# A change to a kernel

A Trainium2 kernel in Tile. Each change is traced through the code before it is run; then its result is given, and at the end why.

## The kernel

This version passes the check below. Parts that the changes do not touch are left out, as marked.

~~~python
from contextlib import ExitStack
import concourse.bass as bass
import concourse.tile as tile
from concourse import bass_isa, mybir
from concourse.bass import ds
from concourse.masks import make_identity
from concourse._compat import with_exitstack
F32 = mybir.dt.float32
BF16 = mybir.dt.bfloat16
I32 = mybir.dt.int32
AF = mybir.ActivationFunctionType
ALU = mybir.AluOpType
AX = mybir.AxisListType
PSUM = bass.MemoryType.PSUM
DRAM = bass.MemoryType.DRAM
DVE = mybir.EngineType.DVE
SP = mybir.EngineType.SP
P = 128
NREL = 10
EMB = 16
RS = 32
WN = 12
KW = NREL * WN
WIDE = (17, 25, 33, 40, 48)
WZ = WIDE[-1]
SPREAD = 64
G = 16
QB = 4
GB = 6
OB = 6
GQ = 8
AHEAD = 2
BEHIND = 2
LAND = 2
DB = 8
Q = 32
L = 40
CT = 128
YB = 512
RN = 2 * YB
RW = RN + WZ
RT = 11
KSEEN = (1, 17)
READY = 5
LOW = 1 << 13
OFF = 80
W = 128
GT = 125
EPS = 1e-5
FAR = 1 << 20
@with_exitstack
def rgcn_resnorm_kernel(ctx: ExitStack, tc: tile.TileContext, x, src, dst, attr, w_rel1, root1, b1,
                        w_rel2, root2, b2, out):
    nc = tc.nc
    N, C = x.shape
    E = src.shape[0]
    D = attr.shape[1]
    CE = CT * P
    NT = -(-E // P)
    NCH = -(-NT // CT)
    parts = [(t, min(QB, NT - t)) for t in range(0, NT, QB)]
    NPT = len(parts)
    CP = CT // QB
    NPAD = N + W
    starts = list(range(0, N - YB - 2 * P, YB))
    starts += list(range(starts[-1] + YB, N, P))
    NBLK = len(starts)
    def done_after(k):
        if k == NBLK - 1:
            return NT
        f = starts[k + 1] / N
        t = int((E * f + 5 * (E * f * (1 - f)) ** 0.5) / P) + 2
        if t >= NT:
            return NT
        return min(a + n for a, n in parts if a + n >= t)
    HALF = NT * P - E
    STEP = P * N // E
# ... lines 78 to 81 left out
    def finished_in(k):
        return -(-done_after(k) // QB) - 1 + BEHIND
    K0, K1 = KSEEN
    NR = (NT - QB * (finished_in(K0) + READY)) // RT
    T0 = NT - RT * NR
    ER = RT * P
# ... lines 88 to 95 left out
    def table_of(t):
        e = max(i for i, (_, r) in enumerate(epochs) if T0 + RT * r <= t)
        return e % 2
    room, groups, slots = {}, [], 0
    for k, a, b in rows_of:
        f = starts[k + 1] / N
        cap = min(ER, int(ER * (1 - f) + 5 * (ER * f * (1 - f)) ** 0.5) + 1)
        cuts = [(a, b, cap)] if b < NR else [(a, b - 1, cap), (b - 1, b, cap)]
        for a, b, cap in cuts:
            if b == NR:
                cap += -(slots + cap) % P
            groups.append((a, b, cap, slots))
            for r in range(a, b):
                room[r] = (slots, cap)
                slots += cap
    assert slots % P == 0 and all(cap <= ER for _, _, cap, _ in groups)
    NT2 = slots // P
    row_of_slot = [r for r in range(NR) for _ in range(room[r][1])]
    def floor_of(t):
        return starts[sum(done_after(k) <= t for k in range(NBLK - 1))]
    def bounds(t):
        return max(0, t * STEP - OFF, floor_of(t)), min(N - 1, t * STEP + OFF)
    def bounds2(u):
        a, b = row_of_slot[u * P], row_of_slot[u * P + P - 1]
        return STEP * (T0 + RT * a) - OFF, min(N - 1, STEP * (T0 + RT * (b + 1)) + OFF)
    def width2(u):
        r = row_of_slot[u * P + P - 1]
        f = 1 - starts[max(k for k, a in epochs if a <= r) + 1] / N
        return min(w for w in WIDE if w >= 11.6 / f + 1)
    const = ctx.enter_context(tc.tile_pool(name="const", bufs=1))
    dram = ctx.enter_context(tc.tile_pool(name="dram", bufs=1, space=DRAM))
    fin = ctx.enter_context(tc.tile_pool(name="fin", bufs=1))
    small = ctx.enter_context(tc.tile_pool(name="small", bufs=2))
    ps_f = ctx.enter_context(tc.tile_pool(name="ps_f", bufs=2, space=PSUM))
    hD = dram.tile([N, C], F32, name="hD")
    hT = dram.tile([C, N], F32, name="hT")
    XH = [dram.tile([N, 2 * C], F32, name=f"XH{i}") for i in range(2)]
    T2 = dram.tile([C, N], F32, name="T2")
    KD = dram.tile([1, L + NT * P + L], F32, name="KD")
    CN = dram.tile([1, NT * P], F32, name="CN")
    LA = dram.tile([1, NT2 * P], F32, name="LA")
    LK = dram.tile([1, NT2 * P], F32, name="LK")
    counts = dram.tile([RS, NPAD], F32, name="counts")
    fast = ctx.enter_context(ExitStack())
    keep = fast.enter_context(tc.tile_pool(name="keep", bufs=1))
    rows_ = fast.enter_context(tc.tile_pool(name="rows", bufs=2))
    gpool = fast.enter_context(tc.tile_pool(name="gpool", bufs=GB))
    dpool = fast.enter_context(tc.tile_pool(name="dpool", bufs=OB))
    first_layer = ExitStack()
    ps_z = first_layer.enter_context(tc.tile_pool(name="ps_z", bufs=5, space=PSUM))
    ps_c = first_layer.enter_context(tc.tile_pool(name="ps_c", bufs=1, space=PSUM))
    prep = first_layer.enter_context(tc.tile_pool(name="prep", bufs=1))
    eqp = first_layer.enter_context(tc.tile_pool(name="eqp", bufs=2))
    ident = const.tile([P, P], F32, name="ident")
    make_identity(nc, ident)
    idxE = keep.tile([P, NT], I32, name="idxE")
    keyE = keep.tile([P, NT], F32, name="keyE")
    wE = keep.tile([P, NT], F32, name="wE")
    seenE = keep.tile([P, NT - T0], F32, name="seenE")
    cc = keep.tile([P, 2, NREL, RW], F32, name="cc")
    def chunk_rows(c):
        return min(CT, NT - c * CT)
    def rows_from(to, a, c, left, n):
        p = chunk_rows(c)
        last = c == NCH - 1
        full = p - 1 if last else p
        nc.sync.dma_start(to[:full, :n], bass.AP(a.tensor, a.offset + c * CE - left, [[P, full], [1, n]]))
        if last:
            m = n
            nc.sync.dma_start(to[full:p, :m], bass.AP(a.tensor, a.offset + E - P - left, [[P, 1], [1, m]]))
    behind = mybir.DependencyInfo(mybir.DependencyClass.NoSync, mybir.DependencyReason.SCHED_ONLY)
    first_index = None
    def early(c, ins):
        if c < 1:
            tc.keep_in_program_order(ins)
            if first_index:
                tc.add_manual_dep(ins.ins, first_index.ins.name, behind, reason="the first gather waits for it")
        return ins
    def later(ins):
        for f in ahead:
            tc.add_manual_dep(ins.ins, f.ins.name, behind, reason="the first counts wait for it")
    def turned(t, c, shift=0):
        t0 = max(0, c * CT - shift)
        p = c * CT + chunk_rows(c) - t0
        p = min(p, CT - shift if c == 0 else CT) if c < NCH - 1 else p
        pt = ps_f.tile([P, YB], F32, name="pf")
        nc.tensor.transpose(pt[:, :p], t[:p], ident[:p, :p])
        return pt, t0, p
    def to_edges(to, at, c):
        pt, t0, p = at
        return early(c, nc.vector.tensor_copy(to[:, t0:t0 + p], pt[:, :p]))
    def sources_in(c):
        p = chunk_rows(c)
        s_i = prep.tile([P, P], I32, name="s_i")
        rows_from(s_i, src, c, 0, P)
        return s_i
    def sources_turned(c, s_i):
        p = chunk_rows(c)
        s_f = prep.tile([P, P], F32, name="s_f")
        early(c, nc.vector.tensor_copy(s_f[:p], s_i[:p]))
        return turned(s_f, c)
    def sources(c):
        return to_edges(idxE, sources_turned(c, sources_in(c)), c)
    ahead = []
    first_index = sources(0)
    columns = const.tile([P, W], F32, name="columns")
    nc.gpsimd.iota(columns, pattern=[[1, W]], base=0, channel_multiplier=0,
                   allow_small_or_imprecise_dtypes=True)
    iota = columns
    pads = const.tile([P, L + 1], I32, name="pads")
    nc.gpsimd.iota(pads, pattern=[[1, L + 1]], base=FAR, channel_multiplier=0)
    lane = const.tile([P, P], F32, name="lane")
    nc.gpsimd.iota(lane, pattern=[[1, P]], base=0, channel_multiplier=P,
                   allow_small_or_imprecise_dtypes=True)
    even = keep.tile([NCH, CT], F32, name="even")
    nc.gpsimd.iota(even, pattern=[[STEP, CT]], base=0, channel_multiplier=STEP * CT,
                   allow_small_or_imprecise_dtypes=True)
    wide = keep.tile([P, NREL, WZ], F32, name="wide")
    nc.gpsimd.iota(wide, pattern=[[SPREAD, NREL], [1, WZ]], base=0, channel_multiplier=0,
                   allow_small_or_imprecise_dtypes=True)
    place = const.tile([P, 1], F32, name="place")
    nc.gpsimd.iota(place, pattern=[[0, 1]], base=0, channel_multiplier=1, allow_small_or_imprecise_dtypes=True)
    low = const.tile([P, 1], F32, name="low")
    nc.gpsimd.iota(low, pattern=[[0, 1]], base=16 * (STEP * T0 - OFF), channel_multiplier=16 * STEP * RT,
                   allow_small_or_imprecise_dtypes=True)
    riota = const.tile([P, NREL], F32, name="riota")
    nc.vector.tensor_scalar(riota, iota[:, :NREL], -1.0, float(NREL), op0=ALU.mult, op1=ALU.add)
    identb = const.tile([P, P], BF16, name="identb")
    nc.vector.tensor_copy(identb, ident)
    eps = const.tile([P, 1], F32, name="eps")
    nc.vector.memset(eps, EPS)
    own = const.tile([P, P], F32, name="own")
    first = float(chunk_rows(NCH - 1) * P) - 0.5
    nc.vector.tensor_scalar(own, lane, first + HALF, None, op0=ALU.is_gt)
    nc.vector.tensor_scalar(lane, lane, first, None, op0=ALU.is_lt)
    nc.vector.tensor_tensor(own, own, lane, op=ALU.add)
    fl = const.tile([P, 1], F32, name="fl")
    nc.vector.memset(fl, 0.0)
    negs = const.tile([1, HALF], F32, name="negs")
# ... lines 235 to 237 left out
    flag_i = const.tile([1, 1], I32, name="flag_i")
    b_i = keep.tile([NCH, CT], I32, name="b_i")
# ... lines 240 to 244 left out
    def places():
        off = keep.tile([NCH, CT], F32, name="off")
        early(0, nc.vector.tensor_tensor(off, b_i, even, op=ALU.subtract))
        b_f = keep.tile([NCH, CT], F32, name="b_f")
        lows = keep.tile([NCH, CT], F32, name="lows")
# ... lines 250 to 257 left out
        early(0, nc.vector.tensor_scalar(lows, lows, float(P), None, op0=ALU.mult))
# ... lines 259 to 267 left out
        worst = keep.tile([NCH, 1], F32, name="worst")
        nc.vector.tensor_reduce(worst, off, axis=AX.X, op=ALU.max)
        nc.vector.tensor_tensor(fl[:NCH], fl[:NCH], worst, op=ALU.max)
    seen_below = keep.tile([P, 1], F32, name="seen_below")
    rooms = keep.tile([P, 1], F32, name="rooms")
    def row_limits():
# ... lines 274 to 276 left out
        some = keep.tile([P, 1], F32, name="some")
# ... lines 278 to 286 left out
    def weights_in():
        for l, (wr, ro, bi) in enumerate(((w_rel1, root1, b1), (w_rel2, root2, b2))):
            t = const.tile([P, NREL, C], F32, name=f"w{l}")
            later(nc.sync.dma_start(t, wr.rearrange("r d o -> d r o")))
            wsb.append(t)
            t = const.tile([P, C], F32, name=f"root{l}")
            later(nc.sync.dma_start(t, ro))
            rsb.append(t)
            t = const.tile([P, 1], F32, name=f"b{l}")
            later(nc.sync.dma_start(t, bi.rearrange("(c o) -> c o", o=1)))
            bsb.append(t)
    def argmax(c, ty, v, p, n, pool, ri, top):
        early(c, nc.vector.tensor_reduce(top[:p], v, axis=AX.X, op=ALU.max))
        eq = pool.tile([P, n, NREL], F32, name="eq")
        nc.vector.tensor_tensor(eq[:p], v, top[:p, :, None].to_broadcast([p, n, NREL]), op=ALU.is_equal)
        nc.vector.tensor_tensor(eq[:p], eq[:p], ri[:p, None, :].to_broadcast([p, n, NREL]), op=ALU.mult)
        nc.vector.tensor_reduce(top[:p], eq[:p], axis=AX.X, op=ALU.max)
        nc.vector.tensor_scalar(ty, top[:p], -1.0, float(NREL), op0=ALU.mult, op1=ALU.add)
    def attributes_in(c, q):
        p = chunk_rows(c)
        n = p - 1 if c == NCH - 1 else p
        m = prep.tile([P, Q * D], F32, name=f"m{q % 2}")
        d = nc.sync.dma_start(m[:n], bass.AP(attr.tensor, attr.offset + (c * CE + q * Q) * D, [[P * D, n], [1, Q * D]]))
        if n < p:
            nc.sync.dma_start(m[n:p], bass.AP(attr.tensor, attr.offset + (E - P + q * Q) * D, [[P * D, 1], [1, Q * D]]))
        if c == 1:
            later(d)
        return m
    def types_in(c):
        p = chunk_rows(c)
        last = c == NCH - 1
        d_i = prep.tile([P, P + L + 1], I32, name="d_i")
        if last:
            nc.vector.tensor_copy(d_i[:p, P:], pads[:p])
            q = p - 1
            nc.sync.dma_start(d_i[:q], bass.AP(dst.tensor, dst.offset + c * CE, [[P, q], [1, P + L + 1]]))
            nc.sync.dma_start(d_i[q:p, :P], bass.AP(dst.tensor, dst.offset + E - P, [[P, 1], [1, P]]))
        else:
            rows_from(d_i, dst, c, 0, P + L + 1)
        return d_i, prep.tile([P, P], F32, name="ty"), [attributes_in(c, q) for q in range(2)]
    def types_part(c, got, q):
        p = chunk_rows(c)
        argmax(c, got[1][:p, q * Q:(q + 1) * Q], got[2][q][:p].rearrange("p (j d) -> p j d", d=D)[:, :, EMB:EMB + NREL],
               p, Q, prep, riota, prep.tile([P, Q], F32, name="top"))
        if q + 2 < P // Q:
            got[2].append(attributes_in(c, q + 2))
    def types_out(c, got):
        p = chunk_rows(c)
        last = c == NCH - 1
        n = p - 1 if last else p
        d_i, ty, _ = got
        d_f = prep.tile([P, P + L + 1], F32, name="d_f")
        early(c, nc.vector.tensor_copy(d_f[:p], d_i[:p]))
        k = prep.tile([P, P], F32, name="k")
        nc.vector.scalar_tensor_tensor(k[:p], d_f[:p, :P], 16.0, ty[:p], op0=ALU.mult, op1=ALU.add)
        o = L + c * CE
        nc.sync.dma_start(KD[0, o:o + n * P].rearrange("(p e) -> p e", e=P), k[:n])
        if last:
            nc.sync.dma_start(KD[:, L + E - P + HALF:L + E], k[n:p, HALF:])
        return d_f
    def keys_turned(c, got, d_f):
        p = chunk_rows(c)
        key = prep.tile([P, P], F32, name="key")
        nc.vector.tensor_scalar(key[:p], d_f[:p, :P], d_f[:p, 0:1], None, op0=ALU.subtract)
        nc.vector.scalar_tensor_tensor(key[:p], got[1][:p], float(WN), key[:p], op0=ALU.mult, op1=ALU.add)
        return turned(key, c)
    def checked(c, d_f):
        p = chunk_rows(c)
        bad = prep.tile([P, P], F32, name="bad")
        far = prep.tile([P, P], F32, name="far")
# ... lines 357 to 359 left out
        f = prep.tile([P, 2], F32, name="f")
        nc.vector.tensor_reduce(f[:p, 0:1], bad[:p], axis=AX.X, op=ALU.max)
        nc.vector.tensor_tensor(f[:p, 1:2], d_f[:p, P - 1:P], d_f[:p, 0:1], op=ALU.subtract)
        nc.vector.tensor_scalar(f[:p, 1:2], f[:p, 1:2], float(WN) - 0.5, None, op0=ALU.is_gt)
        nc.vector.tensor_reduce(f[:p, 0:1], f[:p], axis=AX.X, op=ALU.max)
        nc.vector.tensor_tensor(fl[:p], fl[:p], f[:p, 0:1], op=ALU.max)
    def window_of(c):
        t0 = max(0, c * CT - 1)
        p = min(NT, (c + 1) * CT - 1) - t0 if c < NCH - 1 else NT - t0
        return t0, p, p - 1 if c == NCH - 1 else p
    def keys_in(c):
        t0, p, n = window_of(c)
        kh = prep.tile([P, P + 2 * L], F32, name="kh")
        d = nc.sync.dma_start(kh[:n], bass.AP(KD.tensor, KD.offset + t0 * P, [[P, n], [1, P + 2 * L]]))
        if c == 0:
            ahead.append(d)
        if n < p:
            nc.sync.dma_start(kh[n:p], bass.AP(KD.tensor, KD.offset + E - P, [[P, 1], [1, P + 2 * L]]))
        return kh
    def same(c, kh, d):
        p = window_of(c)[1]
        R = P + L
        eq = eqp.tile([P, DB, R], BF16, name="eqb")
        fore = bass.AP(kh.tensor, kh.offset + d, [[kh.ap[0][0], p], [1, DB], [1, R]])
        nc.vector.tensor_tensor(eq[:p], kh[:p, None, :R].to_broadcast([p, DB, R]), fore, op=ALU.is_equal)
        return eq
    def summed_up(c, eq, d, pc):
        p = window_of(c)[1]
        R = P + L
        if d == 1:
            pc = ps_c.tile([P, 4, P], F32, name="pc")
        for k in range(0, DB, 4):
            nc.tensor.matmul(pc[:p], identb[:p, :p], eq[:p, k:k + 4, L:], start=(d + k == 1), stop=False)
            back = bass.AP(eq.tensor, eq.offset + k * R + L - d - k, [[eq.ap[0][0], p], [R - 1, 4], [1, P]])
            nc.tensor.matmul(pc[:p], identb[:p, :p], back, start=False, stop=(d + k + 3 == L))
        return pc
    def weights_turned(c, pc):
        t0, p, n = window_of(c)
        cn = prep.tile([P, P], F32, name="cn")
        wp = prep.tile([P, P], F32, name="wp")
        nc.vector.tensor_reduce(cn[:p], pc[:p].rearrange("p k e -> p e k"), axis=AX.X, op=ALU.add)
        nc.vector.tensor_scalar(cn[:p], cn[:p], 1.0, None, op0=ALU.add)
        nc.vector.reciprocal(wp[:p], cn[:p])
        if c == NCH - 1:
            nc.vector.tensor_tensor(wp[:p], wp[:p], own[:p], op=ALU.mult)
        nc.sync.dma_start(CN[0, t0 * P:(t0 + n) * P].rearrange("(p e) -> p e", e=P), cn[:n])
        if n < p:
            nc.sync.dma_start(CN[:, E - P + HALF:E], cn[n:p, HALF:])
        return turned(wp, c, 1)
    def weights_out(c, at):
        to_edges(wE, at, c)
        _, t0, p = at
        for k, r, s in rows_of:
            a, b = max(t0, T0 + RT * r), min(t0 + p, T0 + RT * s)
            if a < b:
                nc.vector.scalar_tensor_tensor(seenE[:, a - T0:b - T0], idxE[:, a:b], float(starts[k + 1]) - 0.5,
                                               wE[:, a:b], op0=ALU.is_lt, op1=ALU.mult)
# ... lines 417 to 434 left out
        at = keys_turned(c, got, d_f)
        yield 1
        checked(c, d_f)
        kh = keys_in(c)
        yield LAND - 1
        to_edges(keyE, at, c)
        pc = eq = None
# ... lines 442 to 448 left out
        at = weights_turned(c, pc)
        yield LAND
        weights_out(c, at)
    def block(k):
        n0 = starts[k]
        n = (starts + [N])[k + 1] - n0
        return n0, n, [(t, min(P, n - t * P)) for t in range(-(-n // P))]
    def rows_dma(sb, dr, k, store):
        n0, n, _ = block(k)
        full = n // P
        pairs = []
        if full:
            pairs.append((sb[:, :full], dr[n0:n0 + full * P, :].rearrange("(t p) c -> p t c", p=P)))
        if n % P:
            pairs.append((sb[:n % P, full], dr[n0 + full * P:n0 + n, :]))
        for a, b in pairs:
            nc.sync.dma_start(b, a) if store else nc.sync.dma_start(a, b)
    zero = const.tile([P, YB], F32, name="zero")
    def rows_in(k):
        last = "e" if k == NBLK - 1 else ""
        xb = fin.tile([P, len(block(k)[2]) if last else 4, C], F32, name="xb" + last)
        rows_dma(xb, x, k, False)
        return xb
    def features_in(k, l, xb):
        n0, n, subs = block(k)
        last = "e" if k == NBLK - 1 else ""
        fT = fin.tile([P, (len(subs) if last else 4) * P], F32, name="fT" + last)
        if l:
            nc.sync.dma_start(fT[:, :n], hT[:, n0:n0 + n])
            return fT
        pt = ps_f.tile([P, YB], F32, name="pf")
        for t, h in subs:
            nc.tensor.transpose(pt[:, t * P:t * P + h], xb[:h, t, :], ident[:h, :h])
        nc.scalar.activation(fT[:, :n], pt[:, :n], AF.Copy)
        return fT
    def summed(fT, k, l):
        n0, n, subs = block(k)
        po = ps_f.tile([P, YB], F32, name="pf")
        nc.tensor.matmul(po[:, :n], rsb[l], fT[:, :n], start=True, stop=False)
        nc.tensor.matmul(po[:, :n], ident, acc[:, n0:n0 + n], start=False, stop=True)
        return shifted(po, k, l)
    def shifted(po, k, l):
        n = block(k)[1]
        a = fin.tile([P, YB], F32, name="a")
        nc.scalar.activation(a[:, :n], po[:, :n], AF.Identity if l else AF.Relu, bias=bsb[l])
        return a
    def block_rows(a, k, l):
        n0, n, subs = block(k)
        pr = ps_f.tile([P, 4, C], F32, name="pf")
        for t, h in subs:
            nc.tensor.transpose(pr[:h, t, :], a[:, t * P:t * P + h], ident)
        if not l:
            nc.sync.dma_start(hT[:, n0:n0 + n], a[:, :n])
            hb = fin.tile([P, 4, C], F32, name="hb")
            for p, s in spans(k):
                nc.scalar.activation(hb[:p, s], pr[:p, s], AF.Copy)
            rows_dma(hb, hD, k, True)
        return pr
    def spans(k):
        n = block(k)[1]
        return [(p, slice(a, b)) for p, a, b in ((P, 0, n // P), (n % P, n // P, -(-n // P))) if p and b > a]
    def normed(k, xb, pr):
        v = fin.tile([P, 4, C], F32, name="v")
        mv = small.tile([P, 4, 2], F32, name="mv")
        rstd = small.tile([P, 4], F32, name="rstd")
# ... lines 514 to 516 left out
        for t, h in subs:
            st = small.tile([P, nc.vector.BN_STATS_DIM], F32, name="st")
# ... lines 519 to 523 left out
        o = fin.tile([P, 4, C], F32, name="o")
# ... lines 525 to 528 left out
    HELD = "clamped to a node on the chip"
    def cleared(l, k, h):
        n0, n, _ = block(k)
        o = n0 % RN
        H = NREL // 2
        nc.scalar.activation(cc[:, l, h * H:(h + 1) * H, o:o + n], zero[:, None, :n].to_broadcast([P, H, n]), AF.Copy)
    def folded(ls, k, w):
        if starts[k] % RN or not k:
            return
        s, e = cc[:, ls, :, :w], cc[:, ls, :, RN:RN + w]
        nc.vector.tensor_tensor(s, s, e, op=ALU.add)
        m = ls.stop - ls.start
        nc.scalar.activation(e, zero[:, None, None, :w].to_broadcast([P, m, NREL, w]), AF.Copy)
    def projected(k, l, last, po=None, more=True):
        n0, n, _ = block(k)
        o = n0 % RN
        if po is None:
            po = ps_f.tile([P, YB], F32, name="pf")
        for r in range(NREL if more else 0):
            nc.tensor.matmul(po[:, :n], wsb[l][:, r, :], cc[:, l, r, o:o + n], start=(r == 0), stop=False)
        w, f = last
        nc.tensor.matmul(po[:, :n], w, f[:, :n], start=not more, stop=True)
        return po
    def stored(hb, b, k):
        rows_dma(hb, XH[b][:, C:], k, True)
    def gathered(g, j, table, idx, n):
        nc.gpsimd.indirect_dma_start(out=g[:, j * C:(j + n) * C], out_offset=None, in_=table,
                                     in_offset=bass.IndirectOffsetOnAxis(ap=idx, axis=0))
    def scaled(g, j, w):
        s = g[:, j * C:(j + 1) * C]
        nc.scalar.activation(s, s, AF.Copy, scale=w)
    def ones(keys, cols, n, w):
        oh = dpool.tile([P, YB], F32, name="oh")
        m = NREL * w
        o = oh[:, :n * m]
        if w == WN:
            nc.vector.tensor_tensor(o.rearrange("p (t m) -> p t m", m=m), cols[:, None, :m].to_broadcast([P, n, m]),
                                    keys[:, :, None].to_broadcast([P, n, m]), op=ALU.is_equal)
        else:
            nc.vector.tensor_tensor(o.rearrange("p (t r n) -> p t r n", r=NREL, n=w),
                                    cols[:, None, :, :w].to_broadcast([P, n, NREL, w]),
                                    keys[:, :, None, None].to_broadcast([P, n, NREL, w]), op=ALU.is_equal)
        return oh
    def offsets(row, t0, n, limits):
        lims = [limits(t0 + j) for j in range(n)]
        lims = [(lo % RN, hi % RN) if lo // RN == hi // RN else (0, RN - 1) for lo, hi in lims]
        vals = nc.values_load_multi_w_load_instructions(
            row, engines=[DVE], min_val=min(a for a, _ in lims), max_val=max(b for _, b in lims),
            skip_runtime_bounds_check_because="clamped to these nodes on the chip")[1]
        return [nc.s_assert_within(v, a, b, skip_runtime_bounds_check_because="clamped to these nodes on the chip")
                for v, (a, b) in zip(vals, lims)]
    def sum_into(ls, zp, at, off, w):
        m = NREL * w
        if ls.stop - ls.start == 2:
            s = cc[:, :, :, ds(off, w)]
            z = zp[:, at:at + 2 * m].rearrange("c (l r n) -> c l r n", r=NREL, n=w)
        else:
            s = cc[:, ls.start, :, ds(off, w)]
            z = zp[:, at:at + m].rearrange("c (r n) -> c r n", n=w)
        nc.vector.tensor_tensor(s, s, z, op=ALU.add)
    class Later:
        def __init__(self):
            self.due = []
        def at(self, t, f):
            self.due.append((t, f))
        def run(self, t):
            while True:
                now = [d for d in self.due if d[0] <= t]
                if not now:
                    return
                for d in now:
                    self.due.remove(d)
                    d[1](t)
        def job(self, t, g, unit):
            def step(t):
                wait = next(g, None)
                if wait is not None:
                    self.at(t + wait * unit, step)
            self.at(t, step)
    ALL, ONE, TWO = slice(0, 2), slice(0, 1), slice(1, 2)
    END = 1 << 30
    def table_rows(b, a):
        n = min(2 * YB, N - a)
        h = n // P * P
        nc.scalar.dma_start(XH[b][a:a + n, :C], x[a:a + n, :])
        if h:
            nc.scalar.dma_start(XH[b][a:a + h, C:].rearrange("(t p) c -> p t c", p=P),
                                zero[:, None, :C].to_broadcast([P, h // P, C]))
        if n - h:
            nc.scalar.dma_start(XH[b][a + h:a + n, C:], zero[:n - h, :C])
    def layer_1():
        todo = Later()
        done = 0
        zps, ohs, xbs, fTs = {}, {}, {}, {}
        offs, row = None, None
        big = [k for k in range(NBLK) if block(k)[1] == YB]
        def finish(k, t):
# ... lines 626 to 635 left out
            def rows_out(_):
                pr = ps_f.tile([P, 4, C], F32, name="pf")
# ... lines 638 to 640 left out
                hb = fin.tile([P, 4, C], F32, name="hb")
# ... lines 642 to 650 left out
            def second(_):
                n0, n, _ = block(k)
                po = projected(k, 1, (rsb[1], a), more=both)
                t2 = fin.tile([P, YB], F32, name="v")
                nc.scalar.activation(t2[:, :n], po[:, :n], AF.Identity, bias=bsb[1])
                nc.sync.dma_start(T2[:, n0:n0 + n], t2[:, :n])
# ... lines 657 to 665 left out
                def fetch(t):
                    xbs[k + 1] = rows_in(k + 1)
                def turn(t):
                    fTs[k + 1] = features_in(k + 1, 0, xbs[k + 1])
# ... lines 670 to 673 left out
        fTs[0] = features_in(0, 0, xbs[0])
        jobs = Later()
        for c in range(1, NCH):
            jobs.job(max(0, (c - 1) * CP - 3) * QB, prepared(c), QB)
        for b in range(2):
            for i, a in enumerate(range(0, N, 2 * YB)):
                jobs.at((1 + (i + b * 13) * 2) * QB, lambda t, b=b, a=a: table_rows(b, a))
        for i, a in enumerate(range(0, NREL * RW, YB)):
            def wipe(t, a=a):
                m = min(YB, NREL * RW - a)
                nc.scalar.activation(cc[:, 1].rearrange("p r n -> p (r n)")[:, a:a + m], zero[:, :m], AF.Copy)
            jobs.at((2 + i) * QB, wipe)
        for p in range(-AHEAD, NPT + BEHIND):
            if p + AHEAD < NPT:
                t0, n = parts[p + AHEAD]
                ohs[p + AHEAD] = ones(keyE[:, t0:t0 + n], columns, n, WN)
            if p < 0:
                continue
            t = p * QB
            if p < NPT:
                t0, n = parts[p]
                g = gpool.tile([P, GQ * C], F32, name="g")
                oh = ohs.pop(p)
                zps[p] = []
                for j in range(n):
# ... lines 699 to 709 left out
                for j in range(n):
                    i = t0 + j
                    if j % 2 == 0:
                        zps[p].append(ps_z.tile([P, YB], F32, name="zp"))
# ... lines 714 to 722 left out
            if q >= 0:
                t0, n = parts[q]
                if t0 % CT == 0:
                    row = rows_.tile([1, CT], I32, name="row")
# ... lines 727 to 754 left out
    d_f = types_out(0, got)
    kh = keys_in(0)
    to_edges(keyE, keys_turned(0, got, d_f), 0)
    checked(0, d_f)
    pc = None
    for d in range(1, L + 1, DB):
        pc = summed_up(0, same(0, kh, d), d, pc)
    weights_out(0, weights_turned(0, pc))
    places()
    row_limits()
# ... lines 765 to 768 left out
    comp = fast.enter_context(tc.tile_pool(name="comp", bufs=1))
    ps_m = fast.enter_context(tc.tile_pool(name="ps_m", bufs=1, space=PSUM))
    ps_y = fast.enter_context(tc.tile_pool(name="ps_y", bufs=3, space=PSUM))
    idxB = comp.tile([P, NT2], I32, name="idxB")
    keyB = comp.tile([P, NT2], F32, name="keyB")
    wB = comp.tile([P, NT2], F32, name="wB")
    rowB = comp.tile([1, NT2], I32, name="rowB")
    def brought_together():
        PADS = 1024
        spans_ = {}
        at = 0
        for name, m in (("A", ER), ("X", PADS + ER), ("Y", PADS + ER), ("K", ER), ("S", ER), ("V", ER)):
            spans_[name] = flat[:NR, at:at + m]
            at += m
        assert at <= NREL * RW
        A, X, Y, K, S, V = (spans_[n] for n in "AXYKSV")
        Si = S.bitcast(I32)
        real = E - (NT - RT) * P
        nc.vector.memset(Si[:, real:], -1)
        for to, a, o in ((Si, src, 0), (A, CN, 0), (K, KD, L)):
            whole = NR - 1 if to is Si else NR
            nc.sync.dma_start(to[:whole], bass.AP(a.tensor, a.offset + o + T0 * P, [[ER, whole], [1, ER]]))
            if whole < NR:
                nc.sync.dma_start(to[whole:NR, :real], bass.AP(a.tensor, a.offset + o + (NT - RT) * P, [[ER, 1], [1, real]]))
        nc.scalar.activation(X[:, :YB], zero[:NR], AF.Copy)
        nc.scalar.activation(X[:, YB:PADS], zero[:NR], AF.Copy)
        nc.scalar.activation(Y[:, :YB], zero[:NR], AF.Copy)
        nc.scalar.activation(Y[:, YB:PADS], zero[:NR], AF.Copy)
        nc.vector.tensor_scalar(V, Si, seen_below[:NR], None, op0=ALU.is_ge)
        nc.vector.scalar_tensor_tensor(A, Si, 128.0, A, op0=ALU.mult, op1=ALU.add)
        nc.vector.tensor_scalar(X[:, PADS:], V, -1.0, 1.0, op0=ALU.mult, op1=ALU.add)
        f = comp.tile([P, 2], F32, name="fB")
        nc.vector.tensor_reduce(f[:NR, 0:1], V, axis=AX.X, op=ALU.add)
        nc.vector.tensor_tensor(f[:NR, 1:2], f[:NR, 0:1], rooms[:NR], op=ALU.is_gt)
        nc.vector.tensor_tensor(fl[:NR], fl[:NR], f[:NR, 1:2], op=ALU.max)
        nc.vector.tensor_scalar(K, K, low[:NR], 0.0, op0=ALU.subtract, op1=ALU.max)
        yield 0
        a, b = X, Y
        for s in range(11):
            m = 1 << s
            nc.vector.tensor_tensor(b[:, PADS:], a[:, PADS:], a[:, PADS - m:PADS + ER - m], op=ALU.add)
            a, b = b, a
            if s % 2:
                yield 1 if s > 6 else 0
        nc.vector.scalar_tensor_tensor(b[:, PADS:], a[:, PADS:], float(LOW), K, op0=ALU.mult, op1=ALU.add)
        d0, d1 = a[:, PADS:].bitcast(I32), b[:, PADS:].bitcast(I32)
        nc.vector.tensor_tensor(d0, b[:, PADS:], V, op=ALU.mult)
        yield 1
        for s in range(11):
            m = 1 << s
            go = ps_m.tile([P, 3 * YB], I32, name="go")[:NR, :ER]
            nc.vector.tensor_scalar(go, d0, LOW << s, None, op0=ALU.bitwise_and)
            nc.vector.scalar_tensor_tensor(d1, go, 0.5, d0, op0=ALU.is_lt, op1=ALU.mult)
            yield 1
            nc.vector.copy_predicated(d1[:, :ER - m], go[:, m:], d0[:, m:])
            nc.vector.copy_predicated(A[:, :ER - m], go[:, m:], A[:, m:])
            d0, d1 = d1, d0
            yield 1
        nc.gpsimd.iota(S, pattern=[[1, ER]], base=0, channel_multiplier=0, allow_small_or_imprecise_dtypes=True)
        nc.vector.tensor_scalar(d0, d0, LOW - 1, None, op0=ALU.bitwise_and)
        nc.vector.scalar_tensor_tensor(A, S, f[:NR, 0:1], A, op0=ALU.is_lt, op1=ALU.mult)
        yield 1
        for r, s, cap, to in groups:
            nc.sync.dma_start(LA[0, to:to + (s - r) * cap].rearrange("(r e) -> r e", e=cap), A[r:s, :cap])
        nc.vector.tensor_scalar(V, S, f[:NR, 0:1], float(LOW - 1), op0=ALU.is_ge, op1=ALU.mult)
        nc.vector.tensor_tensor(V, V, d0, op=ALU.max)
        nc.vector.tensor_scalar(V, V, low[:NR], None, op0=ALU.add)
        for r, s, cap, to in groups:
            nc.sync.dma_start(LK[0, to:to + (s - r) * cap].rearrange("(r e) -> r e", e=cap), V[r:s, :cap])
        yield 1
        for c in range(-(-NT2 // P)):
            yield from listed(c)
    def listed(c):
        u0 = c * P
        p = min(P, NT2 - u0)
        la = comp.tile([P, P], F32, name="la")
        lk = comp.tile([P, P], F32, name="lk")
        for to, a in ((la, LA), (lk, LK)):
            nc.sync.dma_start(to[:p], bass.AP(a.tensor, a.offset + u0 * P, [[P, p], [1, P]]))
        yield 1
        li = comp.tile([P, P], I32, name="li")
        s_f = comp.tile([P, P], F32, name="bs_f")
        nc.vector.tensor_copy(li[:p], la[:p])
        si = comp.tile([P, P], I32, name="si")
        nc.vector.tensor_scalar(si[:p], li[:p], 7, None, op0=ALU.arith_shift_right)
        nc.vector.tensor_copy(s_f[:p], si[:p])
        ps = ps_f.tile([P, YB], F32, name="pf")
        nc.tensor.transpose(ps[:, :p], s_f[:p], ident[:p, :p])
        ki = comp.tile([P, P], I32, name="ki")
        dn = comp.tile([P, P], F32, name="dn")
        nc.vector.tensor_copy(ki[:p], lk[:p])
        nc.vector.tensor_scalar(si[:p], ki[:p], 4, None, op0=ALU.arith_shift_right)
        b = comp.tile([P, 4], F32, name="bB")
        bi = comp.tile([P, 1], I32, name="biB")
        nc.vector.tensor_reduce(b[:p, 0:1], si[:p], axis=AX.X, op=ALU.min)
        nc.vector.tensor_copy(bi[:p], b[:p, 0:1])
        nc.vector.tensor_scalar(bi[:p], bi[:p], RN - 1, None, op0=ALU.bitwise_and)
        nc.scalar.dma_start(rowB[:, u0:u0 + p], bi[:p])
        nc.vector.tensor_scalar(ki[:p], ki[:p], 15, None, op0=ALU.bitwise_and)
        nc.vector.tensor_scalar(dn[:p], si[:p], b[:p, 0:1], None, op0=ALU.subtract)
        key = comp.tile([P, P], F32, name="keyb")
        nc.vector.scalar_tensor_tensor(key[:p], ki[:p], float(SPREAD), dn[:p], op0=ALU.mult, op1=ALU.add)
        yield 1
        nc.vector.tensor_copy(idxB[:, u0:u0 + p], ps[:, :p])
        pk = ps_f.tile([P, YB], F32, name="pf")
        nc.tensor.transpose(pk[:, :p], key[:p], ident[:p, :p])
        v = comp.tile([P, P], F32, name="vB")
        nc.vector.tensor_scalar(v[:p], la[:p], 0.5, None, op0=ALU.is_gt)
        nc.vector.tensor_tensor(dn[:p], dn[:p], v[:p], op=ALU.mult)
        nc.vector.tensor_reduce(b[:p, 1:2], dn[:p], axis=AX.X, op=ALU.max)
        limit = [width2(u) for u in range(u0, u0 + p)]
        nc.vector.memset(b[:, 2:3], float(limit[0]) - 0.5)
        for i in range(1, p):
            if limit[i] != limit[i - 1]:
                nc.vector.tensor_scalar(b[:, 3:4], place, i - 0.5, float(limit[i] - limit[i - 1]), op0=ALU.is_gt, op1=ALU.mult)
                nc.vector.tensor_tensor(b[:, 2:3], b[:, 2:3], b[:, 3:4], op=ALU.add)
        nc.vector.tensor_tensor(b[:p, 1:2], b[:p, 1:2], b[:p, 2:3], op=ALU.is_gt)
        nc.vector.tensor_tensor(fl[:p], fl[:p], b[:p, 1:2], op=ALU.max)
        nc.vector.tensor_scalar(li[:p], li[:p], P - 1, None, op0=ALU.bitwise_and)
        w = comp.tile([P, P], F32, name="wb")
        nc.vector.tensor_scalar(w[:p], li[:p], 1.0, None, op0=ALU.max)
        nc.vector.reciprocal(w[:p], w[:p])
        nc.vector.tensor_tensor(w[:p], w[:p], v[:p], op=ALU.mult)
        yield 1
        nc.vector.tensor_copy(keyB[:, u0:u0 + p], pk[:, :p])
        pw = ps_f.tile([P, YB], F32, name="pf")
        nc.tensor.transpose(pw[:, :p], w[:p], ident[:p, :p])
        yield 1
        nc.vector.tensor_copy(wB[:, u0:u0 + p], pw[:, :p])
        yield 1
    def flagged():
        pf = ps_f.tile([P, YB], F32, name="pf")
        nc.tensor.transpose(pf[0:1, :P], fl, ident)
        flag_f = const.tile([1, 1], F32, name="flag_f")
        nc.vector.tensor_reduce(flag_f, pf[0:1, :P], axis=AX.X, op=ALU.max)
        nc.vector.tensor_copy(flag_i, flag_f)
    def layer_2():
# ... lines 906 to 919 left out
        order = [(second, t + j) for second, t, n, _ in bunches for j in range(n)]
# ... lines 921 to 923 left out
        def done_at(k):
            if k == NBLK - 1:
                return len(order)
            return next((i for i, lo in enumerate(lows) if lo >= starts[k + 1]), len(order))
# ... lines 928 to 930 left out
        todo, jobs = Later(), Later()
        done = 0
        xbs, fTs = {}, {}
        def fetched(k):
            if k < NBLK and k not in xbs:
                n0, n, subs = block(k)
                last = "e" if k == NBLK - 1 else ""
                xbs[k] = rows_in(k)
                fTs[k] = fin.tile([P, (len(subs) if last else 4) * P], F32, name="fT" + last)
                nc.sync.dma_start(fTs[k][:, :n], T2[:, n0:n0 + n])
        def finish(k, i):
# ... lines 942 to 947 left out
            a = fin.tile([P, YB], F32, name="a")
            nc.scalar.activation(a[:, :n], po[:, :n], AF.Copy)
            def turn(_):
                pr = ps_f.tile([P, 4, C], F32, name="pf")
                for b, h in block(k)[2]:
                    nc.tensor.transpose(pr[:h, b, :], a[:, b * P:b * P + h], ident)
                todo.at(i + 2 * u, lambda _: norm(pr))
            def norm(pr):
                normed(k, xbs[k], pr)
                if k + 1 < NBLK - 1:
                    fetched(k + 1)
# ... lines 959 to 962 left out
        fetched(0)
        flag = None
        gs, ohs, zps, offs = {}, {}, {}, {}
        AH, BE = 3, 2
        i = 0
        jobs.job(0, brought_together(), QB)
        NB = len(bunches)
        made = 0
        for p in range(-AH, NB + BE):
            if p + AH < NB:
                second, t0, n, w = bunches[p + AH]
                keys = keyB if second else keyE
                ohs[p + AH] = ones(keys[:, t0:t0 + n], wide if second else columns, n, w)
            if p == -AH:
                jobs.run(0)
            if p < 0:
                continue
            if p < NB:
                second, t0, n, w = bunches[p]
                oh = ohs.pop(p)
                zp = zps[p] = ps_y.tile([P, YB], F32, name="zp")
                for j in range(n):
                    if made % GQ == 0:
                        g = gpool.tile([P, GQ * C], F32, name="g")
                    gs[p, j] = g, made % GQ
                    made += 1
                    idx = (idxB if second else idxE)[:, t0 + j:t0 + j + 1]
                    gathered(g, gs[p, j][1], hD, idx, 1)
                for j in range(n):
                    scaled(*gs[p, j], (wB if second else wE)[:, t0 + j:t0 + j + 1])
                m = NREL * w
                for j in range(n):
# ... lines 995 to 997 left out
                i += n
            if flag is None and i >= len(order) - 8 * QB:
                flagged()
                fetched(NBLK - 1)
            if flag is None and i >= len(order) - 2 * QB:
                flag = 0
            jobs.run(i)
            q = p - BE
            if q >= 0:
                second, t0, n, w = bunches[q]
                for j in range(n):
                    t = t0 + j
                    if (second, t) not in offs:
                        m = min(G, NT2 - t if second else T0 - t)
                        if second:
                            m = min(m, G)
                            vals = offsets(rowB[:, t:t + m], t, m, bounds2)
                        else:
                            if t % CT == 0:
                                row = rows_.tile([1, CT], I32, name="row")
                                nc.scalar.dma_start(row, b_i[t // CT:t // CT + 1, :])
                            vals = offsets(row[:, t % CT:t % CT + m], t, m, bounds)
                        offs = {(second, t + d): v for d, v in enumerate(vals)}
                    sum_into(TWO, zps[q], j * NREL * w, offs[second, t], w)
                del zps[q]
                passed = sum(b[2] for b in bunches[:q + 1])
# ... lines 1024 to 1032 left out
        flag = layer_2()
    fast.close()
    gp = ctx.enter_context(tc.tile_pool(name="gp", bufs=2))
    ga = ctx.enter_context(tc.tile_pool(name="ga", bufs=1))
    gps = ctx.enter_context(tc.tile_pool(name="gps", bufs=1, space=PSUM))
    acc = ga.tile([P, NPAD], F32, name="acc")
    def window(b0, k):
        return nc.s_assert_within(b0 + k * W, 0, N - 1, skip_runtime_bounds_check_because=(
            "a tile's last window starts at or before its greatest node"))
    def relations(ty, dt):
        o = gp.tile([P, RS], dt, name="rel" + ("b" if dt == BF16 else "f"))
        nc.vector.tensor_scalar(o, iota[:, :RS], ty, None, op0=ALU.is_equal)
        return o
    def each_tile(before, stages):
        with tc.For_i(0, E, GT) as e:
            d_i = gp.tile([P, 1], I32, name="gd_i")
            nc.sync.dma_start(d_i[:GT], dst[ds(e, GT)].rearrange("(e o) -> e o", o=1))
            a = gp.tile([P, 1, D], F32, name="ga")
            nc.sync.dma_start(a[:GT, 0], attr[ds(e, GT), :])
            ty = gp.tile([P, 1], F32, name="gty")
            nc.vector.memset(ty, 0.0)
            argmax(2, ty[:GT], a[:GT, :, EMB:EMB + NREL], GT, 1, gp, riota,
                   gp.tile([P, 1], F32, name="gtop"))
            d = gp.tile([P, 1], F32, name="gd")
            mx = gp.tile([P, 2], F32, name="gmx")
# ... lines 1058 to 1062 left out
            gm = gp.tile([P, 2], F32, name="gm")
            nc.gpsimd.partition_all_reduce(gm, mx, P, bass_isa.ReduceOp.max)
            base = gp.tile([P, 1], F32, name="gbase")
            nc.vector.tensor_scalar(base, gm[:, 1:2], -1.0, 0.0, op0=ALU.mult, op1=ALU.max)
            nc.vector.tensor_scalar(base, base, float(N - 1), None, op0=ALU.min)
            bw = gp.tile([P, 2], I32, name="gbw")
            nc.vector.tensor_copy(bw[:, 0:1], base)
            nc.vector.tensor_tensor(d, d, base, op=ALU.subtract)
            span = gp.tile([P, 1], F32, name="gspan")
# ... lines 1072 to 1080 left out
            for body, after in stages:
                dw = gp.tile([P, 1], F32, name="gdw")
# ... lines 1083 to 1088 left out
    def g_count(d, rel, off):
        oh = gp.tile([P, W], BF16, name="gohb")
        nc.vector.tensor_scalar(oh, iota, d, None, op0=ALU.is_equal)
        pc = gps.tile([P, W], F32, name="gpc")
        nc.tensor.matmul(pc[:RS], rel, oh, start=True, stop=True)
        nc.vector.tensor_tensor(acc[:RS, ds(off, W)], acc[:RS, ds(off, W)], pc[:RS], op=ALU.add)
    def g_before(table):
        def before(e, ty):
            rel = relations(ty, F32)
            pt = gps.tile([P, P], F32, name="gpt")
            nc.tensor.transpose(pt[:RS], rel, ident)
            relT = gp.tile([RS, P], F32, name="grelT")
            nc.scalar.activation(relT, pt[:RS], AF.Copy)
            v = gp.tile([P, 1], F32, name="gv")
            nc.vector.memset(v, 0.0)
            s_i = gp.tile([P, 1], I32, name="gs_i")
            nc.sync.dma_start(s_i[:GT], src[ds(e, GT)].rearrange("(e o) -> e o", o=1))
            g = gp.tile([P, C], F32, name="gg")
# ... lines 1107 to 1111 left out
    def g_look(d, st, off):
        relT, v = st[:2]
        cw = gp.tile([RS, W], F32, name="gcw")
        nc.sync.dma_start(cw, counts[:, ds(off, W)])
        pl = gps.tile([P, W], F32, name="gpl")
        nc.tensor.matmul(pl, relT, cw, start=True, stop=True)
        junk = gp.tile([P, W], F32, name="gjunk")
        part = gp.tile([P, 1], F32, name="gpart")
        nc.vector.scalar_tensor_tensor(junk, iota, d, pl, op0=ALU.is_equal, op1=ALU.mult, accum_out=part)
        nc.vector.tensor_tensor(v, v, part, op=ALU.add)
    def g_messages(l):
        def messages(st):
# ... lines 1124 to 1126 left out
            pm = gps.tile([P, C], F32, name="gpm")
            for r in range(NREL):
                vr = gp.tile([P, 1], F32, name="gvr")
                nc.vector.tensor_scalar(vr, ty, float(r), v, op0=ALU.is_equal, op1=ALU.mult)
                gr = gp.tile([P, C], F32, name="ggr")
                nc.vector.tensor_scalar(gr, g, vr, None, op0=ALU.mult)
                pt = gps.tile([P, P], F32, name="gpt")
                nc.tensor.transpose(pt, gr, ident)
                gT = gp.tile([P, P], F32, name="ggT")
                nc.scalar.activation(gT, pt, AF.Copy)
                nc.tensor.matmul(pm, gT, wsb[l][:, r, :], start=(r == 0), stop=(r == NREL - 1))
            ms = gp.tile([P, C], F32, name="gms")
# ... lines 1139 to 1141 left out
    def g_add(d, ms, off):
        oh = gp.tile([P, W], F32, name="gohf")
        nc.vector.tensor_scalar(oh, iota, d, None, op0=ALU.is_equal)
        pc = gps.tile([P, W], F32, name="gpc")
        nc.tensor.matmul(pc, ms, oh, start=True, stop=True)
        nc.vector.tensor_tensor(acc[:, ds(off, W)], acc[:, ds(off, W)], pc, op=ALU.add)
# ... lines 1148 to 1159 left out
_INS = ["x", "src", "dst", "edge_attr_42", "L0_gnn_w_rel1", "L0_gnn_root1", "L0_gnn_b1", "L0_gnn_w_rel2",
        "L0_gnn_root2", "L0_gnn_b2"]
def kernel(**inputs):
# ... lines 1163 to 1169 left out
    for name in _INS:
        a = _np.ascontiguousarray(inputs[name])
        arrays[f"in_{name}_dram"] = a
        args.append(nc.dram_tensor(f"in_{name}_dram", a.shape, _mybir.dt.from_np(a.dtype), kind="ExternalInput").ap())
    shape = _np.shape(inputs["x"])
    args.append(nc.dram_tensor("out_0_dram", shape, _mybir.dt.float32, kind="ExternalOutput").ap())
# ... lines 1176 to 1180 left out
~~~

## The check

Each version is built for the chip and then run in the instruction-level simulator with its race detector on. The run must end, and the outputs must be finite and agree with the reference within bounds. A version can fail by a data race, a semaphore race, a deadlock, NaN or inf, wrong values, a read of memory that it has not written, or a refusal by the build. The simulator fills memory that was never written with NaN and refuses most reads of bytes that still belong to an earlier tile. Tile gives a tile its slot at its first write; tiles of one tag take their slots in the order in which the code first writes them, while other ready work may be reordered; a deadlock over slots is found when the kernel is built. The race detector takes semaphore waits and drains, with what follows from them, as order. Queue order serves between TensorE's matmuls and transposes, except in the row-tile case below; on another engine it does not order a compute instruction's write after an earlier compute instruction's read, whatever the distance. It also counts as data races, when nothing orders them, two engines on one PSUM bank and 32-partition quadrant, reads included; two matmuls from different row tiles of one tiling mode into one bank and quadrant; and two Pool instructions in which different Q7 cores both read or both write the same 16 partitions, the cores being counted from each operand's start partition. A wait on an engine's compute instruction covers its earlier compute instructions. Most reads of SBUF or PSUM bytes last written under another tensor's name are refused, padding included.

## Change 1, to the kernel above

~~~diff
--- before.py
+++ after.py
@@ -21,8 +21,7 @@
 RS = 32
 WN = 12
 KW = NREL * WN
-WIDE = (17, 25, 33, 40, 48)
-WZ = WIDE[-1]
+WZ = 48
 SPREAD = 64
 G = 16
 QB = 4
@@ -121,7 +120,9 @@
     def width2(u):
         r = row_of_slot[u * P + P - 1]
         f = 1 - starts[max(k for k, a in epochs if a <= r) + 1] / N
-        return min(w for w in WIDE if w >= 11.6 / f + 1)
+        w = int(11.6 / f + 1.99)
+        assert w <= WZ
+        return w
     const = ctx.enter_context(tc.tile_pool(name="const", bufs=1))
     dram = ctx.enter_context(tc.tile_pool(name="dram", bufs=1, space=DRAM))
     fin = ctx.enter_context(tc.tile_pool(name="fin", bufs=1))
@@ -220,6 +221,15 @@
                    allow_small_or_imprecise_dtypes=True)
     riota = const.tile([P, NREL], F32, name="riota")
     nc.vector.tensor_scalar(riota, iota[:, :NREL], -1.0, float(NREL), op0=ALU.mult, op1=ALU.add)
+    bank = ps_c.tile([P, YB], F32, name="bank")
+    at = [0]
+    def in_bank(n):
+        at[0] += n
+        assert at[0] <= YB
+        return bank[:, at[0] - n:at[0]]
+    iotaP, riotaP, topP, kpP = in_bank(KW), in_bank(NREL), [in_bank(Q), in_bank(Q)], in_bank(P + 2 * L)
+    nc.vector.tensor_copy(iotaP, columns[:, :KW])
+    nc.vector.tensor_copy(riotaP, riota)
     identb = const.tile([P, P], BF16, name="identb")
     nc.vector.tensor_copy(identb, ident)
     eps = const.tile([P, 1], F32, name="eps")
@@ -327,7 +337,7 @@
     def types_part(c, got, q):
         p = chunk_rows(c)
         argmax(c, got[1][:p, q * Q:(q + 1) * Q], got[2][q][:p].rearrange("p (j d) -> p j d", d=D)[:, :, EMB:EMB + NREL],
-               p, Q, prep, riota, prep.tile([P, Q], F32, name="top"))
+               p, Q, prep, riotaP, topP[q % 2])
         if q + 2 < P // Q:
             got[2].append(attributes_in(c, q + 2))
     def types_out(c, got):
@@ -379,15 +389,17 @@
     def same(c, kh, d):
         p = window_of(c)[1]
         R = P + L
+        if d == 1:
+            nc.vector.tensor_copy(kpP[:p], kh[:p])
         eq = eqp.tile([P, DB, R], BF16, name="eqb")
         fore = bass.AP(kh.tensor, kh.offset + d, [[kh.ap[0][0], p], [1, DB], [1, R]])
-        nc.vector.tensor_tensor(eq[:p], kh[:p, None, :R].to_broadcast([p, DB, R]), fore, op=ALU.is_equal)
+        nc.vector.tensor_tensor(eq[:p], kpP[:p, None, :R].to_broadcast([p, DB, R]), fore, op=ALU.is_equal)
         return eq
     def summed_up(c, eq, d, pc):
         p = window_of(c)[1]
         R = P + L
         if d == 1:
-            pc = ps_c.tile([P, 4, P], F32, name="pc")
+            pc = ps_f.tile([P, 4, P], F32, name="pf")
         for k in range(0, DB, 4):
             nc.tensor.matmul(pc[:p], identb[:p, :p], eq[:p, k:k + 4, L:], start=(d + k == 1), stop=False)
             back = bass.AP(eq.tensor, eq.offset + k * R + L - d - k, [[eq.ap[0][0], p], [R - 1, 4], [1, P]])
@@ -686,7 +698,7 @@
         for p in range(-AHEAD, NPT + BEHIND):
             if p + AHEAD < NPT:
                 t0, n = parts[p + AHEAD]
-                ohs[p + AHEAD] = ones(keyE[:, t0:t0 + n], columns, n, WN)
+                ohs[p + AHEAD] = ones(keyE[:, t0:t0 + n], iotaP, n, WN)
             if p < 0:
                 continue
             t = p * QB
@@ -773,6 +785,10 @@
     keyB = comp.tile([P, NT2], F32, name="keyB")
     wB = comp.tile([P, NT2], F32, name="wB")
     rowB = comp.tile([1, NT2], I32, name="rowB")
+    mask = ps_m.tile([P, 3 * YB], I32, name="go")
+    iotaM = mask[:, ER:ER + KW].bitcast(F32)
+    nc.vector.tensor_copy(iotaM, columns[:, :KW])
+    tables = {WN: iotaM}
     def brought_together():
         PADS = 1024
         spans_ = {}
@@ -802,21 +818,21 @@
         nc.vector.tensor_tensor(f[:NR, 1:2], f[:NR, 0:1], rooms[:NR], op=ALU.is_gt)
         nc.vector.tensor_tensor(fl[:NR], fl[:NR], f[:NR, 1:2], op=ALU.max)
         nc.vector.tensor_scalar(K, K, low[:NR], 0.0, op0=ALU.subtract, op1=ALU.max)
-        yield 0
+        yield 1
         a, b = X, Y
         for s in range(11):
             m = 1 << s
             nc.vector.tensor_tensor(b[:, PADS:], a[:, PADS:], a[:, PADS - m:PADS + ER - m], op=ALU.add)
             a, b = b, a
-            if s % 2:
-                yield 1 if s > 6 else 0
+            if s % 3 == 2:
+                yield 1
         nc.vector.scalar_tensor_tensor(b[:, PADS:], a[:, PADS:], float(LOW), K, op0=ALU.mult, op1=ALU.add)
         d0, d1 = a[:, PADS:].bitcast(I32), b[:, PADS:].bitcast(I32)
         nc.vector.tensor_tensor(d0, b[:, PADS:], V, op=ALU.mult)
         yield 1
         for s in range(11):
             m = 1 << s
-            go = ps_m.tile([P, 3 * YB], I32, name="go")[:NR, :ER]
+            go = mask[:NR, :ER]
             nc.vector.tensor_scalar(go, d0, LOW << s, None, op0=ALU.bitwise_and)
             nc.vector.scalar_tensor_tensor(d1, go, 0.5, d0, op0=ALU.is_lt, op1=ALU.mult)
             yield 1
@@ -830,12 +846,16 @@
         yield 1
         for r, s, cap, to in groups:
             nc.sync.dma_start(LA[0, to:to + (s - r) * cap].rearrange("(r e) -> r e", e=cap), A[r:s, :cap])
-        nc.vector.tensor_scalar(V, S, f[:NR, 0:1], float(LOW - 1), op0=ALU.is_ge, op1=ALU.mult)
+        top = float(16 * (STEP * RT + 2 * OFF) + 15)
+        nc.vector.tensor_scalar(V, S, f[:NR, 0:1], top, op0=ALU.is_ge, op1=ALU.mult)
         nc.vector.tensor_tensor(V, V, d0, op=ALU.max)
-        nc.vector.tensor_scalar(V, V, low[:NR], None, op0=ALU.add)
+        nc.vector.tensor_scalar(V, V, top, low[:NR], op0=ALU.min, op1=ALU.add)
         for r, s, cap, to in groups:
             nc.sync.dma_start(LK[0, to:to + (s - r) * cap].rearrange("(r e) -> r e", e=cap), V[r:s, :cap])
         yield 1
+        widest = ps_m.tile([P, 3 * YB], F32, name="go")[:, :NREL * WZ].rearrange("p (r n) -> p r n", n=WZ)
+        nc.vector.tensor_copy(widest, wide)
+        tables[WZ] = widest
         for c in range(-(-NT2 // P)):
             yield from listed(c)
     def listed(c):
@@ -965,14 +985,14 @@
         gs, ohs, zps, offs = {}, {}, {}, {}
         AH, BE = 3, 2
         i = 0
-        jobs.job(0, brought_together(), QB)
+        jobs.job(3 * QB, brought_together(), QB)
         NB = len(bunches)
         made = 0
         for p in range(-AH, NB + BE):
             if p + AH < NB:
                 second, t0, n, w = bunches[p + AH]
                 keys = keyB if second else keyE
-                ohs[p + AH] = ones(keys[:, t0:t0 + n], wide if second else columns, n, w)
+                ohs[p + AH] = ones(keys[:, t0:t0 + n], tables[WZ if second else WN], n, w)
             if p == -AH:
                 jobs.run(0)
             if p < 0:
@@ -999,7 +1019,6 @@
             if flag is None and i >= len(order) - 8 * QB:
                 flagged()
                 fetched(NBLK - 1)
-            if flag is None and i >= len(order) - 2 * QB:
                 flag = 0
             jobs.run(i)
             q = p - BE
~~~

### Trace

1. The diff in order.
 - `WIDE` goes and `WZ = 48` keeps its value. `width2` returns `int(11.6 / f + 1.99)`.
 - `bank`, one PSUM tile in `ps_c`, holds `iotaP`, `riotaP`, two `topP` and `kpP`.
 - `types_part` passes `riotaP` and `topP[q % 2]`. `same` copies `kh` into `kpP`.
 - `pc` moves from `ps_c` to `ps_f`, tag `pf`. Layer 1's `ones` reads `iotaP`.
 - Layer 2: `mask` is the one `go` tile, with `iotaM` in its tail, and `widest` is a second tile of tag `go`.
 - The yields of `brought_together` and its start shift. The pad value becomes `top`. `flag = 0` comes earlier.

2. PSUM space. Layer 1 has `ps_f` 2, `ps_z` 5 and `ps_c` 1, which is 8 banks. `pc` no longer has a tag in `ps_c`, so `bank` takes that bank. Its columns are 120 + 10 + 32 + 32 + 208 = 402, under the assert of 512. Layer 2 has 2 + 3 + 3 = 8, and `widest` shares the three banks of tag `go`. Both fit.

3. Are the new operands legal for VectorE, which may take at most one tensor input from PSUM?
 - `argmax`: the first reduce reads `v` in SBUF and writes PSUM in F32. `is_equal` reads `v` and `top` (PSUM). `mult` reads `eq` (SBUF) and `ri` (PSUM). The second reduce reads `eq`. The last op reads `top` alone.
 - `same`: `kpP` in PSUM, `fore` still from `kh` in SBUF.
 - `ones`: `cols` in PSUM, `keys` in SBUF.
 - `copy_predicated` reads `go` from PSUM and the data from SBUF, as its operands were placed before.
 Every PSUM write is a 4-byte dtype and starts at partition 0. No instruction has two PSUM inputs.

4. Who else touches these banks? The printed users of `bank`, `mask` and `widest` are all `nc.vector`; GpSimd writes `columns` and `wide` in SBUF. So no second engine meets them in a bank and quadrant. Reuse of `kpP` across chunks is a write after earlier reads of the same tile, which Tile's access history orders by semaphore.

5. Are the bytes written before they are read? `iotaP` and `riotaP` are filled on all 128 partitions at setup, before any chunk's types. `topP` is written by the first reduce. `kpP[:p]` is copied at `d == 1`, 208 columns; `same` reads `:R`, 168. `kh` gets all 208 columns in rows `:n` and in `n:p`. `at = [0]` is used only while the five slices are cut, so later locals called `at` do no harm.

6. Can `pc` in tag `pf` (2 slots) deadlock? It lives from its first matmul at `d == 1` to the reduce in `weights_turned`, across yields of `prepared` (partly left out). Its completion needs `eqb` tiles, `kpP` and `identb`, none of which needs a `pf` slot. `weights_turned` takes its `pf` tile only after `cn`, which is made after the last read of `pc`. In chunk 0 `keys_turned` has been copied out by `to_edges` first. While `pc` stands, `features_in`, `projected` and the row transposes have the other slot, and each printed one is drained by an operation that needs no third slot. `finish` in layer 1 is partly left out. On the printed lines no cycle forms; the cost is waiting.

7. Accumulation in `pc`: `start=(d + k == 1)` clears its own bank only, and the other `pf` tile has another bank. No second group opens in it. Fine.

8. `mask`: `iotaM` covers columns 1408 to 1527 of 1536, and `go` covers 0 to 1407 on `:NR`. They are disjoint. `ones` with `w == 12` reads 120 columns, all written on 128 partitions.

9. `widest` needs the slot that `mask` holds, while first-kind bunches emitted later still read `iotaM`. Is that a cycle? The job starts at unit 3. Yields: one gives 4, `s = 2, 5, 8` give 7, the next gives 8, 22 more give 30, two more give 32. So `widest` is coded near unit 32. Its copy must be held until the last `iotaM` reader. Those readers need `keyE`, an `oh` slot and earlier matmuls, none of which depends on `widest`. `listed` does not read it either. Only second-kind `ones` do. A cycle would need a first-kind bunch behind a second-kind one. The `bunches` lines are left out; `T0` splits the tiles so that rows begin after the first kind, and sums run in rising node order. Other ready work may pass the held copy, so the slot is freed.

10. Is `tables[WZ]` set, and `keyB` written, before the first second-kind `ones`? `T0` is at least `QB * (finished_in(1) + 5)`. N and E are not printed. With STEP 8, block 2 starts at node 1024, thus about 128 tiles, plus the five-sigma margin gives about 136; `finished_in(1)` is 35 and `T0` is at least 160. The first second-kind bunch is then about index 40 or later, and its `ones` is coded at index 37 or later, after a `jobs.run` of 37 units. `widest` is at 32, `idxB` at 34, `keyB` at 35, `wB` at 36. The delay of 5 units eats most of the slack, yet order holds. Later chunks come 5 units apart, while 128 tiles take 32 units.

11. Width. For `x = 11.6 / f + 1 <= 48`, `int(x + 0.99) <= 48`, so the assert holds where the old `min` found a value. With f near 0.92 the width is 14 instead of 17: for one full tile the passing code tolerates a span of 12, and 12 / 0.92 is about 13. `listed` computes `limit` from the same `width2`, so an overrun raises `fl` rather than dropping a node silently. A bunch of three at 14 takes 420 columns; the count per bunch is in left-out lines. `wide` at `:w` stays within 48.

12. Pads. `top` is 16 * (STEP * RT + 160) + 15, which is 3983 at STEP 8, below `LOW - 1`. A real key lies at most STEP*RT + 2*OFF nodes above `low`, so `min` cuts nothing real. The low four bits stay 15, giving key 960 or more, beyond 9 * 64 + 47, and the weight is 0. An all-pad tile now bases at the upper end of `bounds2`, nearer than before. Immediate first and `[P, 1]` second is a legal pair of scalars.

13. `flag = 0` directly after `flagged()`: all `fl` writes of `listed` end near unit 70, well before the last 32 tiles. The remaining readers of `flag` are left out.

14. Weighing: no certain fault is found. The riskiest access is `widest` taking the slot of `mask` while `iotaM` is still read; it closes on `tables[WZ if second else WN]`, with all first-kind bunches first. Next come `pc` in `pf` and the smaller slack before `keyB`. The forecast is a pass, with a slot deadlock as the main remaining danger.

Verdict before the run: it passes the check (chance of passing: 75 in 100).

### Result

The version deadlocked.

~~~text
DeadlockException: Deadlock detected!
Tile go_21958 (needed by I-21959, InstTensorCopy from kernel.py::857) is waiting for a slot of tag 'go' (without tag= or offset=, a tile's tag is its name) of pool 'ps_m' (bufs=1); all of that tag's slots are held by go_20645.
Tile zp_21970 (needed by I-21988, InstMatmult from kernel.py::1016) is waiting for a slot of tag 'zp' (without tag= or offset=, a tile's tag is its name) of pool 'ps_y' (bufs=3); all of that tag's slots are held by zp_21807, zp_21837, zp_21937.
Tile la_22194 (needed by I-22196, InstDMACopy from kernel.py::867) is waiting for a slot of tag 'la' (without tag= or offset=, a tile's tag is its name) of pool 'comp' (bufs=1); all of that tag's slots are held by la_21960.
If the tiles on a line above must be live at the same time, raise bufs= for their tag or give some of them another tag.
  line 1195, in kernel: with _tile.TileContext(nc) as tc:
~~~

## Trying a fix

The first line names `widest`: `go_21958`, for the copy into it, wants the only slot of `go`, held by `mask` (`go_20645`). Change 1 made `mask` long-lived: `iotaM` in its tail is read by first-kind `ones` coded after that copy, so its release lies behind them. They need `oh` slots freed by matmuls, and the next bunch's matmul waits for `zp_21970`. The oldest holder, `zp_21807`, is drained by the `sum_into` coded just after `jobs.run`, thus after the copy. Likely the VectorE work behind the held copy, including the readers of `la_21960`, does not pass it, contrary to step 9. A repair can remove the second allocation. Columns 0 to 479 of `mask` are free once `go` is finished, so `widest` can be a view there, with no extra bank.

~~~diff
--- before.py
+++ after.py
@@ -854,5 +854,5 @@
             nc.sync.dma_start(LK[0, to:to + (s - r) * cap].rearrange("(r e) -> r e", e=cap), V[r:s, :cap])
         yield 1
-        widest = ps_m.tile([P, 3 * YB], F32, name="go")[:, :NREL * WZ].rearrange("p (r n) -> p r n", n=WZ)
+        widest = mask[:, :NREL * WZ].bitcast(F32).rearrange("p (r n) -> p r n", n=WZ)
         nc.vector.tensor_copy(widest, wide)
         tables[WZ] = widest
~~~

The copy into `widest` now waits for earlier uses of `go`, all coded before it, and never for `mask` to be released. The 480 columns lie below column 1408, where `iotaM` starts, and are written on all 128 partitions before second-kind `ones` read them. PSUM space stays at eight banks. Remaining risks are a fault that the deadlock hid in the narrower widths or the later job start, and the rearranged bitcast view. A pass is likely. Chance of passing: 82 in 100.

The patched version passed the check.

The pass confirms that a view inside `mask` closes the deadlock. It does not confirm that VectorE work stays behind a held copy; the patched version was not run on a chip. The patch cures the fault for the check and gives up only a separate tile for `widest`. That first-kind `ones` are "coded after that copy" rests on left-out `bunches` lines. No other printed place needs mending.

## Why change 1 failed

The deciding rule is that a tile keeps its slot until all its accessors are done, also those traced after the next tile of its tag. It comes from the Tile rules and the message. At STEP 8, which step 10 assumes, `widest` is coded near unit 32 while the first kind runs to about bunch 40, so readers of `iotaM` are traced behind a copy that waits for them. The message lists no wait for an `oh` slot and does not name what holds `sum_into`. Likely it kept its place behind the copy on VectorE.

In the first kernel each `go` was short-lived, and `ones` read `columns` and `wide` in SBUF, so no slot of `ps_m` stayed held by a table.

On a chip. The build stops while the instructions are being ordered, so no program exists and nothing reaches a chip.

The trace in hindsight. Step 9 found the very slot and then closed it with "Other ready work may pass the held copy, so the slot is freed". "May" was taken as "will". The step also listed the needs of the later `ones` as "`keyE`, an `oh` slot and earlier matmuls, none of which depends on `widest`" and stopped there. Those matmuls need `zp` slots out of three, and the `sum_into` that frees them is on VectorE too. With `BE` at 2, it is traced after the copy for all three holders.

The claim that a cycle needs a first-kind bunch behind a second-kind one does not hold: first-kind bunches behind the copy can suffice. Step 10's own numbers, 32 for `widest` and about 40 for the end of the first kind, pointed to such bunches. Step 14 leaned on all first-kind bunches coming first; relative to the copy they do not. Step 2 checked bank space, not lifetime. The printed loop, `bufs=1` and those numbers were enough to rate the cycle as a serious fault.

To carry over. When a long-lived view is put into a tile whose tag is used again, list its readers traced after the tile that needs its slot (with `bufs=1`, the next tile of that tag), and follow each one's own slot needs through to the instruction that frees them. Do not rely on the scheduler passing a blocked copy on the same engine.
